# A change to a kernel

A Trainium2 kernel in Tile. Each change is traced through the code before it is run; then its result is given, and at the end why.

## The inputs

The reference program's inputs, by name, type and shape:

~~~text
x: float32 [8192, 32]
src: int32 [262144]
dst: int32 [262144]
edge_attr_32: float32 [262144, 32]
edge_attr_4: float32 [262144, 4]
edge_type_64: int32 [262144]
edge_weight: float32 [262144]
L0_gnn_weight: float32 [64, 32, 32]
L3_gnn_W1: float32 [32, 64]
L3_gnn_b1: float32 [64]
L3_gnn_W2: float32 [64, 256]
L3_gnn_b2: float32 [256]
L3_gnn_si_w0: float32 [8, 8]
L3_gnn_si_w1: float32 [8, 8]
~~~

## The kernel

This version passes the check below. Parts that the changes do not touch are left out, as marked.

~~~python
from contextlib import ExitStack
import numpy as np
import concourse.bacc as bacc
import concourse.bass as bass
import concourse.tile as tile
from concourse import mybir
from concourse._compat import with_exitstack
from concourse.bass_utils import run_bass_kernel_spmd
from concourse.masks import make_identity
FP = mybir.dt.float32
BF = mybir.dt.bfloat16
I32 = mybir.dt.int32
AF = mybir.ActivationFunctionType
OP = mybir.AluOpType
AX = mybir.AxisListType
PSUM = bass.MemoryType.PSUM
DRAM = bass.MemoryType.DRAM
P = 128
N = 8192
E = 262144
D = 32
R = 64
NB = N // P
EPS = 1e-5
ALPHA = 0.25
C110 = 1.0 / np.sqrt(3.0)
SI = 1.0 / np.sqrt(8.0)
TT = E // P
GT = 8
GG = TT // GT
WS = N // GG
WT = 32
LC = 8
NC = E // P
TG = 4
GE = TG * P
NPAD = NB * GE
NSLOT = E + NPAD
NG = NSLOT // GE
SG = 8
NSG = NG // SG
ST = SG * TG
NT = NSLOT // P
W = 40
BC = 16
CH = 64
CC = 512
NCC = P * D // CC
class Flow:
    def __init__(self, tc, engine, name):
        self.e, self.n, self.seen = engine, 0, {}
        self.sem = tc.alloc_semaphore(f"{name}_done")
    def after(self, *marks):
        for sem, n in filter(None, marks):
            if self.seen.get(id(sem), 0) < n:
                self.e.wait_ge(sem, n)
                self.seen[id(sem)] = n
        return self.e
    def mark(self, ins):
        ins.then_inc(self.sem, 1)
        self.n += 1
        self.seen_self = self.n
        return (self.sem, self.n)
class Landing:
    def __init__(self, tc, name):
        self.sem, self.n = tc.alloc_semaphore(name), 0
    def add(self, ins):
        ins.then_inc(self.sem, 16)
        self.n += 16
        return (self.sem, self.n)
    def mark(self):
        return (self.sem, self.n)
MS = 64
RG = 4
NU = N // 8
CB = 256
AW = 41200
@with_exitstack
def in_order(ctx: ExitStack, tc, x, a, w0, w1, b1, w2, si, keep):
    nc = tc.nc
    dram = ctx.enter_context(tc.tile_pool(name="fdram", bufs=1, space=DRAM))
    const = ctx.enter_context(tc.tile_pool(name="fconst", bufs=1))
    pool = ctx.enter_context(tc.tile_pool(name="fps", bufs=1, space=PSUM))
    m = {}
    m["ytab"] = dram.tile([N * R, D], FP, name="fytab")
    m["xtab"] = dram.tile([N, D], FP, name="fxtab")
    m["hist"] = dram.tile([GG + 4, 8, 16], FP, name="fhist")
    m["amat"] = dram.tile([P, NU * 512], FP, name="famat")
    m["cmat"] = dram.tile([P, NU * 512], BF, name="fcmat")
    def sb(name, shape, dt=FP):
        m[name] = const.tile(shape, dt, name="f_" + name)
# ... lines 92 to 104 left out
    m["bank"] = pool.tile([P, 8, 512], FP, name="bank")
    res = keep.tile([P, NB, D], FP, name="x_a")
    m["x_a"] = res
    bad = keep.tile([1, 1], I32, name="bad")
    with tc.tile_critical():
        raw_layers(tc, x, a, w0, w1, b1, w2, si, m, bad)
    return res, bad
def raw_layers(tc, x, a, w0, w1, b1, w2, si, m, bad):
    nc = tc.nc
    PE, V, A, G, S = (Flow(tc, e, n) for e, n in ((nc.tensor, "pe"), (nc.vector, "dve"), (nc.scalar, "act"),
# ... lines 115 to 120 left out
    class Carve:
        def __init__(self, at=0):
            self.at = at
        def __call__(self, *shape, dt=FP, parts=P):
# ... lines 125 to 130 left out
            assert self.at <= AW, self.at
            if len(shape) == 2:
                v = v.rearrange("p (a b) -> p a b", b=shape[1])
            elif len(shape) == 3:
                v = v.rearrange("p (a b c) -> p a b c", b=shape[1], c=shape[2])
            elif len(shape) == 4:
                v = v.rearrange("p (a b c d) -> p a b c d", b=shape[1], c=shape[2], d=shape[3])
            return v
    def load(q, sem, dest, source):
        return Landing(tc, sem).add(q.e.dma_start(dest, source))
    def now(f):
        return (f.sem, f.n)
    def own(f, ins):
        mk = f.mark(ins)
        f.after(mk)
        return mk
    cut = Carve()
    meta_l = cut(P, 32, dt=BF)
# ... lines 149 to 153 left out
    st_c = cut(2, 4, 2, 256, dt=BF)
    xg = cut(4, WT, D)
    oh = cut(2, 16, P)
    win = cut(GG, D)
# ... lines 158 to 184 left out
    x_in = load(A, "ld_xt", xT.rearrange("p j n -> p (j n)"), a["xT"])
    w_ld = Landing(tc, "ld_w0")
    for q in range(4):
        w_in = w_ld.add(S.e.dma_start(w0_s[q * D:(q + 1) * D, :], w0))
# ... lines 189 to 206 left out
    own(G, G.e.affine_select(out=mask, in_=mask, compare_op=OP.is_ge, fill=0.0, base=0,
                             pattern=[[-8, 16], [0, 16]], channel_multiplier=1))
# ... lines 209 to 224 left out
    def beginnings():
        V.after(dst_in, nxt_in, g2)
        own(V, V.e.tensor_tensor(nxt, dsti, nxt, op=OP.is_gt))
# ... lines 228 to 232 left out
        own(V, V.e.tensor_scalar(nxt, dsti, 4, None, op0=OP.arith_shift_right))
# ... lines 234 to 246 left out
        S.after(zm)
        h_ld = Landing(tc, "st_hist")
        for g in (0, GG + 2):
            h_ld.add(S.e.dma_start(hist[g:g + 2].rearrange("g h c -> (g h) c"), z[0:8, 0:32].rearrange("p (h c) -> p h c", c=16)))
# ... lines 251 to 280 left out
        S.after(hm)
        d_ld = Landing(tc, "ld_deg")
        for i in range(4):
            for h in range(2):
# ... lines 285 to 301 left out
        PE.after(vm, g3, *free)
        pm = PE.mark(PE.e.matmul(bank[:, 6, 0:1], upper, pre[:, f, 63:64], start=True, stop=True))
        V.after(pm)
        own(V, V.e.tensor_copy(small[:, 7:8], bank[:, 6, 0:1]))
        own(V, V.e.tensor_scalar(idx, pre[:, 1 - f, :], small[:, 7:8], None, op0=OP.add))
# ... lines 307 to 309 left out
        G.after(im)
        r_ld = Landing(tc, "ld_rec")
        for k in range(64):
            begun["rec"] = r_ld.add(indirect(rg[:, k].rearrange("p s f -> p (s f)"), a["rec"], idx[:, k:k + 1]))
        yield
        own(V, V.e.tensor_reduce(ok[:, 3:4], pre[:, f, :], AX.X, OP.max))
        own(V, V.e.tensor_scalar(ok[:, 0:1], ok[:, 0:1], float(P - 1), None, op0=OP.is_gt))
        own(V, V.e.tensor_scalar(ok[:, 1:2], ok[:, 1:2], 0.0, ok[:, 0:1], op0=OP.is_lt, op1=OP.max))
        own(V, V.e.tensor_scalar(ok[:, 2:3], ok[:, 2:3], 0.0, ok[:, 1:2], op0=OP.is_gt, op1=OP.max))
        om = V.mark(V.e.tensor_scalar(ok[:, 3:4], ok[:, 3:4], float(MS), ok[:, 2:3], op0=OP.is_gt, op1=OP.max))
        PE.after(om)
        pm = PE.mark(PE.e.matmul(bank[0:1, 6, 8:9], ok[:, 3:4], small[:, 1:2], start=True, stop=True))
        yield
        V.after(pm)
        own(V, V.e.tensor_copy(bad, bank[0:1, 6, 8:9]))
        V.after(src_in, row_in)
        begun["row"] = own(V, V.e.scalar_tensor_tensor(row, src, float(R), row, op0=OP.mult, op1=OP.add))
        yield
    def indirect(dest, table, ix):
        return G.e.indirect_dma_start(out=dest, out_offset=None, in_=table,
                                      in_offset=bass.IndirectOffsetOnAxis(ap=ix, axis=0))
    PE.after(x_in, w_in, g1, g3)
    y_ld = [Landing(tc, f"st_y{k}") for k in range(6)]
    freed = [None] * 6
    n = 0
    rest = beginnings()
    for j in range(NB // 4):
        for c in range(4):
            u = (4 * j + c) % 6
            ld = y_ld[u]
            A.after(ld.mark() if ld.n else None)
            V.after(ld.mark() if ld.n else None)
            for q in range(4):
                b = n % 6
                n += 1
                PE.after(freed[b])
                pm = PE.mark(PE.e.matmul(bank[:, b, :], xT[q * D:(q + 1) * D, j, :],
                                         w0_s[q * D:(q + 1) * D, c * 512:(c + 1) * 512], start=True, stop=True))
                Q = V if q == 1 else A
                Q.after(pm)
                o = ys[:, u, q, :]
                freed[b] = Q.mark(Q.e.tensor_copy(o, bank[:, b, :]) if Q is V else Q.e.activation(o, bank[:, b, :], AF.Copy))
            S.after(now(A), now(V))
            ld.add(S.e.dma_start(ytab[j * 4 * P * R:(j + 1) * 4 * P * R, :].rearrange(
                "(q p r) f -> p q (r f)", q=4, p=P)[:, :, c * 512:(c + 1) * 512], ys[:, u]))
            next(rest, None)
    for _ in rest:
        pass
    x_in = load(S, "ld_x", x_a, x.rearrange("(d p) f -> p d f", p=P))
    r0 = begun["row"]
    y_done = [ld.mark() for ld in y_ld]
    g_ld = [Landing(tc, f"gath{k}") for k in range(4)]
    state = {"n": 0}
    taken = [None] * 4
    def gathers(table, ix, s):
        k = state["n"] % 4
        state["n"] += 1
        G.after(taken[k])
        for t in range(WT):
            indirect(xg[:, k, t, :], table[:, :], ix[:, s * WT + t:s * WT + t + 1]).then_inc(g_ld[k].sem, 16)
        g_ld[k].n += 16 * WT
        return k, g_ld[k].mark()
    lnf, lns = m["lnf"], m["lns"]
    x_st = Landing(tc, "st_x")
    ln_last = [None]
    def normalize(l, c, acc, pm, x_in, x_out, x3=None):
        ds = slice(c * LC, (c + 1) * LC)
        y, yc, sq = (lnf[:, k].rearrange("p (d f) -> p d f", f=D) for k in range(3))
        V.after(pm, ln_last[0])
        read = own(V, V.e.tensor_add(y, acc.rearrange("p (d f) -> p d f", f=D), x_in[:, ds, :]))
        own(V, V.e.tensor_reduce(lns[:, 0], y, AX.X, OP.add))
        own(V, V.e.tensor_scalar(lns[:, 1], lns[:, 0], 1.0 / D, None, op0=OP.mult))
        vm = V.mark(V.e.tensor_sub(yc, y, lns[:, 1, :, None].to_broadcast([P, LC, D])))
        A.after(vm)
        V.after(A.mark(A.e.activation(sq, yc, AF.Square)))
        A.after(V.mark(V.e.tensor_reduce(lns[:, 2], sq, AX.X, OP.add)))
        V.after(A.mark(A.e.activation(lns[:, 0], lns[:, 2], AF.Sqrt, bias=eps, scale=1.0 / D)))
        own(V, V.e.reciprocal(lns[:, 3], lns[:, 0]))
        xo = x_out[:, ds, :]
        ln_last[0] = V.mark(V.e.tensor_tensor(xo, yc, lns[:, 3, :, None].to_broadcast([P, LC, D]), op=OP.mult))
        if x3 is not None:
            r1, r2 = y, sq
            V.after(ln_last[0])
            own(V, V.e.tensor_copy(x3[:, ds, 0:D], xo))
            own(V, V.e.tensor_sub(r1, xo, x3[:, ds, 0:D]))
            own(V, V.e.tensor_copy(x3[:, ds, D:2 * D], r1))
            own(V, V.e.tensor_sub(r2, r1, x3[:, ds, D:2 * D]))
            ln_last[0] = V.mark(V.e.tensor_copy(x3[:, ds, 2 * D:], r2))
        if l == 2:
            S.after(ln_last[0])
            x_st.add(S.e.dma_start(xtab.rearrange("(d p) f -> p d f", p=P)[:, ds, :], xo))
        return read
    def windows(c, acc, free):
        d0 = c * LC
        todo = []
        for j in [0, 1, 2, 3, -2, -1, 4]:
            lo, hi = 0, LC
            while 4 * (d0 + lo) + j < 0:
                lo += 1
            while 4 * (d0 + hi - 1) + j >= GG:
                hi -= 1
            if lo < hi:
                todo.append((j, lo, hi))
        wv = win.rearrange("p (d j) f -> p d j f", j=4)
        PE.after(*free)
        for n, (j, lo, hi) in enumerate(todo):
            g0 = 4 * (d0 + lo) + j
            ins = PE.e.matmul(acc[:, lo * D:hi * D].rearrange("p (d f) -> p d f", f=D),
                              shift[:, P - WS * j:2 * P - WS * j], wv[:, g0 // 4:g0 // 4 + hi - lo, g0 % 4, :],
                              start=(n == 0), stop=(n == len(todo) - 1))
        return PE.mark(ins)
    def ready(c):
        return min(GG, 4 * (LC * (c + 1) - 1) + 5)
    def one_hot(o, t, n):
        return V.e.tensor_tensor(o, iota[:, None, :].to_broadcast([P, n, P]),
                                 rel[:, t:t + n, None].to_broadcast([P, n, P]), op=OP.is_equal)
    def slots():
# ... lines 427 to 432 left out
        V.e.tensor_scalar(holdi, srci, 7, None, op0=OP.arith_shift_right)
        own(V, V.e.tensor_tensor(key, key, node[:, :, None].to_broadcast([P, 64, MS]), op=OP.subtract))
        own(V, V.e.tensor_scalar(key, key, 0.0, 1000.0, op0=OP.not_equal, op1=OP.mult))
        own(V, V.e.tensor_scalar(srci, srci, 127, None, op0=OP.bitwise_and))
# ... lines 437 to 442 left out
        for f, dest in ((0, meta_l), (1, meta_k), (2, meta_w)):
            for k4 in range(8):
# ... lines 445 to 447 left out
                for k in range(4):
                    kp = 4 * k4 + k
                    ins = PE.e.transpose(bank[:, 3 + b, k * P:(k + 1) * P],
                                         rg[:, 2 * kp:2 * kp + 2, :, f].rearrange("p h s -> p (h s)"), ident)
                pm = PE.mark(ins)
                A.after(pm)
                free[b] = A.mark(A.e.activation(dest[:, :, 4 * k4:4 * k4 + 4].rearrange("p n k -> p k n"),
                                                bank[:, 3 + b, :].rearrange("p (k n) -> p k n", n=P), AF.Copy))
        return now(A)
    oh_used = [None, None]
    bank_free = [None, None]
    st_ld = [Landing(tc, f"st_m{k}") for k in range(2)]
    w_up = [None]
    units = [0]
    def matrices(i):
        b, pp, k0 = i % 2, i // 2, 16 * (i % 2)
        WB = 24
# ... lines 465 to 475 left out
                                      w_ps[:, wo:wo + 16, None].to_broadcast([P, 16, 64]), op=OP.mult))
        PE.after(vm)
        for q in range(4):
            bk = 3 + 2 * (units[0] % 2)
            PE.after(bank_free[units[0] % 2])
            for j in range(4):
                for h in range(2):
                    hs_ = slice(64 * h, 64 * h + 64)
                    ins = PE.e.matmul(bank[:, bk + h, :].rearrange("p (c s j) -> p c s j", s=64, j=4)[:, :, :, j],
                                      oh_l[hs_, b, 4 * q + j, :], oh_k[hs_, b, 4 * q + j], start=True, stop=True)
            pm = PE.mark(ins)
            A.after(pm, st_ld[b].mark() if q == 0 and st_ld[b].n else None)
            A.e.activation(st_c[:, b, q], bank[:, bk:bk + 2, 0:256], AF.Copy)
            bank_free[units[0] % 2] = am = A.mark(A.e.activation(st_a[:, b, q], bank[:, bk:bk + 2, 256:512], AF.Copy))
            units[0] += 1
        oh_used[b] = pm
        S.after(am)
        st_ld[b].add(S.e.dma_start(amat[:, 2048 * i:2048 * (i + 1)], st_a[:, b].rearrange("p u h c -> p (u h c)")))
        st_ld[b].add(S.e.dma_start(cmat[:, 2048 * i:2048 * (i + 1)], st_c[:, b].rearrange("p u h c -> p (u h c)")))
    NS = TT // WT
    oh_free = [None, None]
    agg_free = [freed[0], freed[0]]
    acc_free = [None]
    G.after(r0, *y_done)
    V.after(*y_done)
    PE.after(*freed)
    FIRST = 2
    made = 0
    done = 0
    per = 512 // D
    for s in range(NS):
        if s == FIRST - 1:
            V.after(slots(), x_in)
        k, landed = gathers(ytab, row, s)
        g0 = s * WT // GT
        for h in range(2):
            V.after(oh_free[h])
            om = V.mark(one_hot(oh[:, h], s * WT + 16 * h, 16))
            PE.after(landed, om)
            for t in range(16):
                g = (s * WT + 16 * h + t) // GT
                bk = (g // per) % 2
                if t % GT == 0 and g % per == 0:
                    PE.after(agg_free[bk])
                c = g % per
                ins = PE.e.matmul(bank[:, bk, c * D:(c + 1) * D], oh[:, h, t, :], xg[:, k, 16 * h + t, :],
                                  start=(t % GT == 0), stop=(t % GT == GT - 1))
            oh_free[h] = pm = PE.mark(ins)
        taken[k] = pm
        g += 1
        if g % per == 0:
            A.after(pm)
            agg_free[bk] = am = A.mark(A.e.activation(win[:, g - per:g, :].rearrange("p g f -> p (g f)"),
                                                      bank[:, bk, :], AF.Copy))
            while done < NB // LC and ready(done) <= g:
                pm = windows(done, bank[:, 2, 0:LC * D], (acc_free[0], am))
                acc_free[0] = normalize(0, done, bank[:, 2, 0:LC * D], pm, x_a, x_b)
                done += 1
        if s >= FIRST:
            upto = min(CB, (s - FIRST + 1) * CB // (NS - FIRST - 1))
            while made < upto:
                matrices(made)
                made += 1
    stored = [ld.mark() for ld in st_ld]
    cut = Carve()
    buf = [cut(16384), cut(16384)]
    x3 = cut(NB, 3 * D, dt=BF)
    sums = cut(2, 512)
    end = (now(PE), now(V), now(A), *stored)
    S.after(*end)
    V.after(now(PE), now(A))
    A.after(now(PE), now(V))
    buf_free = [None, None]
    m_ld = [Landing(tc, f"ld_m{k}") for k in range(2)]
    seq = [(1, c) for c in range(32)] + [(2, c) for c in range(16)]
    land = {}
    def bring(n):
        if n < len(seq):
            l, c = seq[n]
            b = n % 2
            S.after(buf_free[b])
            if l == 1:
                land[n] = m_ld[b].add(S.e.dma_start(buf[b], amat[:, c * 16384:(c + 1) * 16384]))
            else:
                land[n] = m_ld[b].add(S.e.dma_start(buf[b].bitcast(BF), cmat[:, c * 32768:(c + 1) * 32768]))
    bring(0)
    bring(1)
# ... lines 563 to 568 left out
    def turn(l, c, n, am):
# ... lines 570 to 574 left out
        for d in range(nb):
            ins = PE.e.matmul(bank[:, 2 + o, (d0 + d) * D:(d0 + d + 1) * D], sums[0:kk, n % 2, d * P:(d + 1) * P],
                              stack[0:kk, :], start=True, stop=True)
        sum_free[n % 2] = pm = PE.mark(ins)
        if d0 + nb == LC:
            out_free[o] = normalize(l, c * nb // LC, bank[:, 2 + o, 0:LC * D], pm, x_b if l == 1 else x_a,
                                    x_a if l == 1 else x_b, x3 if l == 1 else None)
            outs[0] += 1
    for n, (l, c) in enumerate(seq):
        b = n % 2
        nn = 256 if l == 1 else 512
        if n == 32:
            turn(*pend)
            pend = None
            PE.after(ln_last[0])
        PE.after(land[n], sum_bank[b])
        mv = (buf[b] if l == 1 else buf[b].bitcast(BF)).rearrange("p (u h s j) -> p s u h j", h=2, s=64, j=4)
        for s in range(64):
            if l == 1:
                q = s % 4
                ins = PE.e.matmul(bank[q * D:(q + 1) * D, b, 0:256].rearrange("p (u h j) -> p u h j", h=2, j=4),
                                  x_b[:, s, :], mv[:, s], start=(s < 4), stop=(s >= 60), tile_position=(0, q * D))
            else:
                ins = PE.e.matmul(bank[0:96, b, 0:512].rearrange("p (u h j) -> p u h j", h=2, j=4),
                                  x3[:, s, :], mv[:, s], start=(s == 0), stop=(s == 63))
        buf_free[b] = pm = PE.mark(ins)
        bring(n + 2)
        kk = 128 if l == 1 else 96
        A.after(pm, sum_free[b])
        sum_bank[b] = am = A.mark(A.e.activation(
            sums[0:kk, b, 0:nn].rearrange("p (u j h) -> p u h j", h=2, j=4),
            bank[0:kk, b, 0:nn].rearrange("p (u h j) -> p u h j", h=2, j=4), AF.Copy))
        if pend:
            turn(*pend)
        pend = (l, c, n, am)
    turn(*pend)
    cut = Carve()
    xg = cut(4, WT, D)
    win = cut(GG, D)
    free = [now(PE), now(V), now(A)]
    taken[:] = [None] * 4
    G.after(*free)
    w1_s = cut(64)
    b1_s = cut(1)
    w2_s = cut(256)
    hs = cut(3, 512)
    si_s, sis = cut(P), cut(P)
    z = cut(NB, D)
    zx = cut(2, P)
    ef = cut(3, 2, 512)
    sh = cut(3, WT, 4)
    a0 = cut(2, WT, 16)
    vs = cut(WT, 8, 3)
    a1 = cut(WT, 8)
    vm = cut(2, WT, 3, 8)
    MW = 344
    NP, NO = 5, 5
    p = cut(NP, 4, MW)
    pr = cut(2, 4, 64)
    red = cut(2, 4, 8)
    oh = cut(NO, 4, P)
    r1 = cut(24)
    S.after(*free)
    V.after(*free)
    c_ld = Landing(tc, "ld_c")
    for q in range(4):
        c_ld.add(S.e.dma_start(w1_s[q * D:(q + 1) * D, :], w1))
    c_ld.add(S.e.dma_start(b1_s[0:64], b1))
    c_ld.add(S.e.dma_start(w2_s[0:65], w2))
    zm = V.mark(V.e.memset(si_s, 0.0))
    for k in range(3):
        hm = V.mark(V.e.memset(hs[64:65, k], 1.0))
    S.after(zm)
    for q in range(4):
        c_in = c_ld.add(S.e.dma_start(si_s[q * D:(q + 1) * D, q * D:(q + 1) * D], si))
    e_ld = [Landing(tc, f"ld_ef{k}") for k in range(3)]
    s_ld = [Landing(tc, f"ld_sh{k}") for k in range(3)]
    ef_free, sh_free = [None] * 3, [None] * 3
    NQ = TT // 4
    G.after(x_st.mark())
    batch = {}
    def fetch(s):
        k = s % 3
        S.after(ef_free[k], sh_free[k])
        e_in = e_ld[k].add(S.e.dma_start(ef[:, k], a["ea32"][:, 2 * s:2 * s + 2, :]))
        s_in = s_ld[k].add(S.e.dma_start(sh[:, k].rearrange("p t c -> p (t c)"),
                                         a["ea4"][:, 4 * s * WT:4 * (s + 1) * WT]))
        batch[s] = dict(e=e_in, s=s_in)
    def factors(s):
        k, landed = gathers(xtab, src, s)
        b = batch[s]
        b["xg"] = k
        shv = sh[:, s % 3]
        u = s % 2
        V.after(b["s"])
        sm = V.mark(V.e.tensor_scalar(shv, shv, ALPHA, None, op0=OP.mult))
        V.after(landed, sm)
        xv = xg[:, k]
        v = xv[:, :, 8:].rearrange("p t (i m) -> p t i m", m=3)
        vmk = V.mark(V.e.tensor_tensor(vs, v, shv[:, :, None, 1:4].to_broadcast([P, WT, 8, 3]), op=OP.mult))
        V.e.tensor_tensor(a0[:, u, :, 0:8], xv[:, :, 0:8], shv[:, :, 0:1].to_broadcast([P, WT, 8]), op=OP.mult)
        V.e.tensor_tensor(vm[:, u].rearrange("p t m i -> p t i m"), v,
                          shv[:, :, None, 0:1].to_broadcast([P, WT, 8, 3]), op=OP.mult)
        V.after(vmk)
        rm = V.mark(V.e.tensor_reduce(a1, vs, AX.X, OP.add))
        V.after(rm)
        b["f"] = V.mark(V.e.tensor_scalar(a0[:, u, :, 8:16], a1, float(C110), None, op0=OP.mult))
    V.after(c_in)
    V.after(V.mark(V.e.tensor_scalar(sis, si_s, float(SI), None, op0=OP.mult)))
    fetch(0)
    fetch(1)
    fetch(2)
    PE.after(*free)
    A.after(*free)
    sv = (V.sem, V.n)
    zf = [None, None]
    for j in range(NB // 4):
        xv = x_b[:, 4 * j:4 * j + 4, :].rearrange("p d f -> p (d f)")
        u = j % 2
        PE.after(zf[u])
        tm = PE.mark(PE.e.transpose(bank[:, 3 + u, 0:P], xv, ident))
        A.after(tm)
        am = A.mark(A.e.activation(zx[:, u], bank[:, 3 + u, 0:P], AF.Copy))
        PE.after(am, sv)
        pm = PE.mark(PE.e.matmul(bank[:, 5 + u, 0:P], zx[:, u], sis, start=True, stop=True))
        V.after(pm)
        zf[u] = zm = V.mark(V.e.tensor_add(z[:, 4 * j:4 * j + 4, :].rearrange("p d f -> p (d f)"),
                                           bank[:, 5 + u, 0:P], xv))
    PE.after(*zf)
    A.after(c_in, hm)
    h_free = zm
    w_free = [zm, zm]
    agg_free = [zm, zm]
    quad = {}
    w_mark = {}
    nxt = [0]
    done = 0
    def w_bank():
        k = nxt[0] % 2
        nxt[0] += 1
        return k, bank[:, 3 + 2 * k:5 + 2 * k, :].rearrange("p b (h c) -> p (b h) c", c=256)
    def hidden(q):
        s, r = q // 8, q % 4
        k = s % 3
        PE.after(batch[s]["e"], quad.get(q - 1, {}).get("h", h_free))
        pm = PE.mark(PE.e.matmul(bank[0:64, 2, :], w1_s[r * D:(r + 1) * D, :],
                                 ef[r * D:(r + 1) * D, k, (q % 8) // 4, :], start=True, stop=True))
        if q % 8 == 7:
            ef_free[k] = pm
        A.after(pm, quad.get(q - 3, {}).get("w"))
        quad[q] = dict(h=A.mark(A.e.activation(hs[0:64, q % 3], bank[0:64, 2, :], AF.Relu, bias=b1_s[0:64])))
    factors(0)
    PE.after(c_in)
    hidden(0)
    for q in range(NQ + 4):
# ... lines 730 to 739 left out
        if 0 <= c < NQ:
            g = c // 2
            PE.after(quad[c + 2]["v"], agg_free[g % 2] if c % 2 == 0 else None)
            for t in range(4):
                ins = PE.e.matmul(bank[:, g % 2, 0:MW], oh[:, c % NO, t, :], p[:, c % NP, t, :],
                                  start=(c % 2 == 0 and t == 0), stop=(c % 2 == 1 and t == 3))
            quad[c]["a"] = PE.mark(ins)
        prev = (V.sem, V.n)
        if q % 8 == 6 and q // 8 + 1 < NS:
            s = q // 8 + 1
            factors(s)
        V.after(prev)
        if q < NQ:
            V.after(batch[q // 8]["f"])
        V.after(quad.get(q - NP, {}).get("a"))
        ins = None
        if 0 <= q - 2 < NQ:
            c = q - 2
            ins = V.e.tensor_tensor(p[:, c % NP, :, 320:344].rearrange("p t (o m) -> p t o m", m=3),
                                    red[:, c % 2, :, :, None].to_broadcast([P, 4, 8, 3]),
                                    sh[:, (c // 8) % 3, (c % 8) * 4:(c % 8) * 4 + 4, None, 1:4].to_broadcast([P, 4, 8, 3]),
                                    op=OP.mult)
        if 0 <= q - 1 < NQ:
            ins = V.e.tensor_reduce(red[:, (q - 1) % 2], pr[:, (q - 1) % 2].rearrange("p t (o i) -> p t o i", i=8),
                                    AX.X, OP.add)
        if q < NQ:
            k, wp = quad[q]["k"]
            s, u = q // 8, (q // 8) % 2
            qs = slice((q % 8) * 4, (q % 8) * 4 + 4)
            pq = p[:, q % NP]
            V.after(quad[q]["w"])
            V.e.tensor_tensor(pr[:, q % 2].rearrange("p t (o i) -> p t o i", i=8),
                              wp[:, :, 128:192].rearrange("p t (o i) -> p t o i", i=8),
                              xg[:, batch[s]["xg"], qs, None, 0:8].to_broadcast([P, 4, 8, 8]), op=OP.mult)
            V.e.tensor_tensor(pq[:, :, 0:128].rearrange("p t (o k) -> p t o k", k=16),
                              wp[:, :, 0:128].rearrange("p t (o k) -> p t o k", k=16),
                              a0[:, u, qs, None, :].to_broadcast([P, 4, 8, 16]), op=OP.mult)
            for mm in range(3):
                V.e.tensor_tensor(pq[:, :, 128 + 64 * mm:192 + 64 * mm].rearrange("p t (o i) -> p t o i", i=8),
                                  wp[:, :, 192:256].rearrange("p t (o i) -> p t o i", i=8),
                                  vm[:, u, qs, mm, None, :].to_broadcast([P, 4, 8, 8]), op=OP.mult)
            ins = one_hot(oh[:, q % NO], 4 * q, 4)
        if ins is not None:
            d = V.mark(ins)
            if q < NQ + 2:
                quad.setdefault(q, {})["v"] = d
            if q < NQ:
                w_free[k] = d
                if q % 8 == 7:
                    taken[batch[s]["xg"]] = d
            if 0 <= q - 2 < NQ and (q - 2) % 8 == 7:
                s = (q - 2) // 8
                sh_free[s % 3] = d
                if s + 3 < NS:
                    fetch(s + 3)
        c = q - 3
        if 0 <= c < NQ and c % 2 == 1:
            g = c // 2
            V.after(quad[c]["a"])
            V.e.tensor_reduce(win[:, g, 0:8], bank[:, g % 2, 0:128].rearrange("p (o k) -> p o k", k=16), AX.X, OP.add)
            rm = V.mark(V.e.tensor_reduce(r1, bank[:, g % 2, 128:320].rearrange("p (mo i) -> p mo i", i=8), AX.X, OP.add))
            V.after(rm)
            gm = V.mark(V.e.tensor_tensor(win[:, g, 8:].rearrange("p (o m) -> p o m", m=3),
                                          bank[:, g % 2, 320:344].rearrange("p (o m) -> p o m", m=3),
                                          r1.rearrange("p (m o) -> p o m", o=8), op=OP.add))
            agg_free[g % 2] = gm
            while done < NB // LC and ready(done) <= g + 1:
                k, wp = w_bank()
                acc = bank[:, 3 + 2 * k, 0:LC * D]
                w_free[k] = normalize(3, done, acc, windows(done, acc, (w_free[k], gm)), z, x_a)
                done += 1
@with_exitstack
def any_order(ctx: ExitStack, tc, x, src, dst, ea32, ea4, et, ew, w0, w1, b1, w2, si, out):
    nc = tc.nc
    V, A, G, T = nc.vector, nc.scalar, nc.gpsimd, nc.tensor
    dram = ctx.enter_context(tc.tile_pool(name="dram", bufs=1, space=DRAM))
    const = ctx.enter_context(tc.tile_pool(name="const", bufs=1))
    recs = dram.tile([NSLOT, W], FP, name="recs")
    ytab = dram.tile([N * R, D], FP, name="ytab")
    xtabs = [dram.tile([N, D], FP, name=f"xtab{i}") for i in range(3)]
    parts = [dram.tile([NG, P, D], FP, name=f"parts{i}") for i in range(4)]
    ident = const.tile([P, P], FP, name="ident")
    make_identity(nc, ident)
    iota_n = const.tile([P, P], FP, name="iota_n")
    G.iota(iota_n, pattern=[[1, P]], base=0, channel_multiplier=0, allow_small_or_imprecise_dtypes=True)
    iota_p = const.tile([P, 1], FP, name="iota_p")
    G.iota(iota_p, pattern=[[0, 1]], base=0, channel_multiplier=1, allow_small_or_imprecise_dtypes=True)
    eps = const.tile([P, 1], FP, name="eps")
    V.memset(eps, EPS)
    ones_f = const.tile([P, P], FP, name="ones_f")
    V.memset(ones_f, 1.0)
    gsel = const.tile([P, 5, NB], FP, name="gsel")
    with ExitStack() as ph:
        big = ph.enter_context(tc.tile_pool(name="big", bufs=1))
        wk = ph.enter_context(tc.tile_pool(name="wk", bufs=2))
        rp = ph.enter_context(tc.tile_pool(name="rp", bufs=3))
        ps = ph.enter_context(tc.tile_pool(name="ps", bufs=1, space=PSUM))
        dst_i = big.tile([P, NC], I32, name="dst_i")
        nc.sync.dma_start(dst_i, dst.rearrange("(p c) -> p c", p=P))
        src_i = big.tile([P, NC], I32, name="src_i")
        A.dma_start(src_i, src.rearrange("(p c) -> p c", p=P))
        et_i = big.tile([P, NC], I32, name="et_i")
        A.dma_start(et_i, et.rearrange("(p c) -> p c", p=P))
        ew_s = big.tile([P, NC], FP, name="ew_s")
        nc.sync.dma_start(ew_s, ew.rearrange("(p c) -> p c", p=P))
        bk_i = big.tile([P, NC], I32, name="bk_i")
        V.tensor_scalar(bk_i, dst_i, 7, None, op0=OP.arith_shift_right)
        bk = big.tile([P, NC], BF, name="bk")
        V.tensor_copy(bk, bk_i)
        lo_i = big.tile([P, NC], I32, name="lo_i")
        V.tensor_scalar(lo_i, dst_i, 127, None, op0=OP.bitwise_and)
        cnt = big.tile([P, NB], FP, name="cnt")
        for b in range(NB):
            eq = wk.tile([P, NC], BF, name="eq")
            V.tensor_scalar(eq, bk, float(b), None, op0=OP.is_equal, op1=OP.add, accum_out=cnt[:, b:b + 1])
        upper = big.tile([P, P], FP, name="upper")
        V.tensor_scalar(upper, iota_n, iota_p, None, op0=OP.is_gt)
        upper_b = big.tile([P, P], BF, name="upper_b")
        V.tensor_copy(upper_b, upper)
        ones_b = big.tile([P, P], BF, name="ones_b")
        V.memset(ones_b, 1.0)
        def groups_of(shape, n, name):
            i = big.tile(shape, I32, name=name + "_i")
            V.tensor_scalar(i, n, float(GE - 1), None, op0=OP.add)
            j = big.tile(shape, I32, name=name + "_j")
            V.tensor_scalar(j, i, GE.bit_length() - 1, None, op0=OP.arith_shift_right)
            f = big.tile(shape, FP, name=name)
            V.tensor_copy(f, j)
            return f
        nb_ps = ps.tile([NB, P], FP, name="pa")
        T.matmul(nb_ps, cnt, ones_f, start=True, stop=True)
        pg = groups_of([NB, P], nb_ps, "pg")
        gs_ps = ps.tile([P, NB], FP, name="pa")
        T.matmul(gs_ps, pg, upper[:NB, :NB], start=True, stop=True)
        gstart = big.tile([P, NB], FP, name="gstart")
        V.tensor_copy(gstart, gs_ps)
        ge_ps = ps.tile([P, NB], FP, name="pa")
        T.matmul(ge_ps, pg, ident[:NB, :NB], start=True, stop=True)
        gend = big.tile([P, NB], FP, name="gend")
        V.tensor_add(gend, gstart, ge_ps)
        gid = big.tile([P, 5], FP, name="gid")
        G.iota(gid, pattern=[[P, 5]], base=0, channel_multiplier=1, allow_small_or_imprecise_dtypes=True)
        for c in range(5):
            lt = big.tile([P, NB], FP, name="lt")
            V.tensor_scalar(lt, gend, gid[:, c:c + 1], None, op0=OP.is_gt)
            V.scalar_tensor_tensor(gsel[:, c, :], gstart, gid[:, c:c + 1], lt, op0=OP.is_le, op1=OP.mult)
        nn_ps = ps.tile([P, 1], FP, name="pa")
        cnt2 = big.tile([P, NB, 2], FP, name="cnt2")
        V.tensor_copy(cnt2, cnt[:, :, None].to_broadcast([P, NB, 2]))
        T.matmul(nn_ps, cnt2.rearrange("p b h -> p (b h)"), ones_f[:, :1], start=True, stop=True)
        pn = big.tile([P, 2], FP, name="pn")
# ... lines 891 to 893 left out
        half = big.tile([P, NB, 2], FP, name="half")
        G.iota(half, pattern=[[2, NB], [0, 2]], base=0, channel_multiplier=0, allow_small_or_imprecise_dtypes=True)
        par_i = big.tile([P, 1], I32, name="par_i")
        G.iota(par_i, pattern=[[0, 1]], base=0, channel_multiplier=1)
        par_j = big.tile([P, 1], I32, name="par_j")
        V.tensor_scalar(par_j, par_i, 1, None, op0=OP.bitwise_and)
        par = big.tile([P, 1], FP, name="par")
        V.tensor_copy(par, par_j)
        even = big.tile([P, 1], FP, name="even")
        V.tensor_scalar(even, par, -1.0, 1.0, op0=OP.mult, op1=OP.add)
        m2 = big.tile([P, P], FP, name="m2")
        V.tensor_scalar(m2, half.rearrange("p b h -> p (b h)"), iota_p, even, op0=OP.is_gt, op1=OP.mult)
        pre_ps = ps.tile([P, 2], FP, name="pa")
        T.matmul(pre_ps, m2, pn, start=True, stop=True)
        pre = big.tile([P, 2], FP, name="pre")
        V.tensor_copy(pre, pre_ps)
        tot_ps = ps.tile([P, 1], FP, name="pa")
        T.matmul(tot_ps, even.to_broadcast([P, P]), pn[:, 0:1], start=True, stop=True)
        sc = big.tile([P, 8], FP, name="sc")
# ... lines 913 to 915 left out
        bix = big.tile([P, 1], FP, name="bix")
# ... lines 917 to 919 left out
        V.tensor_scalar(s_(4), s_(3), float(GE), s_(2), op0=OP.mult, op1=OP.add)
# ... lines 921 to 923 left out
        jv = big.tile([P, half_ge], FP, name="jv")
        G.iota(jv, pattern=[[1, half_ge]], base=0, channel_multiplier=0, allow_small_or_imprecise_dtypes=True)
        V.tensor_scalar(s_(7), par, float(half_ge), None, op0=OP.mult)
        jw = big.tile([P, half_ge], FP, name="jw")
        V.tensor_scalar(jw, jv, s_(7), None, op0=OP.add)
        used = big.tile([P, half_ge], FP, name="used")
        V.tensor_scalar(used, jw, s_(1), s_(6), op0=OP.is_lt, op1=OP.mult)
        ppos = big.tile([P, half_ge], I32, name="ppos")
        V.scalar_tensor_tensor(ppos, jw, s_(5), used, op0=OP.add, op1=OP.add)
        prec = big.tile([P, W], FP, name="prec")
        V.memset(prec, 0.0)
        V.memset(prec[:, 2:3], float(P))
        def scatter(pos, rec):
            st = G.indirect_dma_start(
                out=recs[:, :], out_offset=bass.IndirectOffsetOnAxis(ap=pos, axis=0), in_=rec, in_offset=None)
            tc.declare_no_dep(st.ins, group="recs", reason="each edge has a row of its own")
            tc.add_to_no_dep_group("recs", st.ins)
        iota_b = big.tile([P, NB, BC], BF, name="iota_b")
        G.iota(iota_b, pattern=[[1, NB], [0, BC]], base=0, channel_multiplier=0, allow_small_or_imprecise_dtypes=True)
        before = big.tile([P, BC, BC], BF, name="before")
        V.tensor_tensor(before, iota_n[:, :BC, None].to_broadcast([P, BC, BC]),
                        iota_n[:, None, :BC].to_broadcast([P, BC, BC]), op=OP.is_gt)
        w0_s = big.tile([D, R * D], FP, name="w0_s")
        nc.sync.dma_start(w0_s, w0)
        x_t = big.tile([P, NB, D], FP, name="x_t")
        A.dma_start(x_t, x.rearrange("(j p) d -> p j d", p=P))
        def table(j):
            tp = ps.tile([D, P], FP, name="pt")
            T.transpose(tp, x_t[:, j, :], ident)
            xT = wk.tile([D, P], FP, name="xT")
            A.activation(xT, tp, AF.Copy)
            yp = ps.tile([P, R * D], FP, name="py")
            for k in range(4):
                T.matmul(yp[:, k * 512:(k + 1) * 512], xT, w0_s[:, k * 512:(k + 1) * 512], start=True, stop=True)
            ys = wk.tile([P, R * D], FP, name="ys")
            A.activation(ys, yp, AF.Copy)
            nc.sync.dma_start(ytab[j * P * R:(j + 1) * P * R, :].rearrange("(p r) d -> p (r d)", p=P), ys)
        run = wk.tile([P, NB], FP, name="run")
        V.tensor_scalar(run, gstart, float(GE), None, op0=OP.mult)
        ea32_v = ea32.rearrange("(p c) d -> p c d", p=P)
        ea4_v = ea4.rearrange("(p c) d -> p c d", p=P)
        for ch in range(NC // CH):
            cs = slice(ch * CH, (ch + 1) * CH)
            e32 = rp.tile([P, CH, D], FP, name="e32", bufs=2)
            nc.sync.dma_start(e32, ea32_v[:, cs, :])
            e4 = rp.tile([P, CH, 4], FP, name="e4", bufs=2)
            A.dma_start(e4, ea4_v[:, cs, :])
            rec = rp.tile([P, CH, W], FP, name="rec")
# ... lines 972 to 979 left out
            pw = wk.tile([P, nk, BC, BC], BF, name="pw")
# ... lines 981 to 985 left out
            pos = wk.tile([P, nk, BC], FP, name="pos")
            V.tensor_reduce(pos, pw, AX.X, OP.add)
            sel = wk.tile([P, nk, BC], FP, name="sel")
            for k in range(nk):
                oh = wk.tile([P, NB, BC], BF, name="oh")
                V.tensor_tensor(oh, iota_b, bkc[:, k, None, :].to_broadcast([P, NB, BC]), op=OP.is_equal)
                s = wk.tile([P, NB], BF, name="s")
                with nc.allow_low_precision(reason="whole numbers up to 16"):
                    V.tensor_reduce(s, oh, AX.X, OP.add)
                pp = ps.tile([P, 2, NB], FP, name="pp", bufs=2)
                T.matmul(pp[:, 0], upper_b, s, start=True, stop=True)
                T.matmul(pp[:, 1], ones_b, s, start=True, stop=True)
                base = wk.tile([P, NB], FP, name="base")
                V.tensor_add(base, run, pp[:, 0])
                nrun = wk.tile([P, NB], FP, name="run")
                V.tensor_add(nrun, run, pp[:, 1])
                run = nrun
                pr = wk.tile([P, NB, BC], FP, name="pr")
                V.tensor_tensor(pr, oh, base[:, :, None].to_broadcast([P, NB, BC]), op=OP.mult)
                V.tensor_reduce(sel[:, k], pr.rearrange("p b c -> p c b"), AX.X, OP.add)
            posi = wk.tile([P, CH], I32, name="posi", bufs=3)
# ... lines 1007 to 1009 left out
            for k in range(2):
                table(2 * ch + k)
        for k in range(half_ge):
            scatter(ppos[:, k:k + 1], prec)
    keep = ctx.enter_context(tc.tile_pool(name="keep", bufs=1))
    meta = keep.tile([P, NT, 4], FP, name="meta")
    xa = keep.tile([NB, P * D], FP, name="xa")
    xb = keep.tile([NB, P * D], FP, name="xb")
    nc.sync.dma_start(xa, x.rearrange("(b n) d -> b (n d)", b=NB))
    recs_v = recs.rearrange("(g p t) w -> p g (t w)", p=P, t=TG)
    def gather(dest, table, idx):
        G.indirect_dma_start(out=dest, out_offset=None, in_=table,
                             in_offset=bass.IndirectOffsetOnAxis(ap=idx, axis=0))
    def layer(l, table, x_in, x_out):
        with ExitStack() as ph:
            sb = ph.enter_context(tc.tile_pool(name=f"sb{l}", bufs=2))
            pst = ph.enter_context(tc.tile_pool(name=f"ps{l}", bufs=1, space=PSUM))
            if l == 3:
                w1_s = sb.tile([P, TG, 64], FP, name="w1_s", bufs=1)
# ... lines 1029 to 1031 left out
                b1_s = sb.tile([64, 1], FP, name="b1_s", bufs=1)
                nc.sync.dma_start(b1_s, b1)
                w2_s = sb.tile([65, 256], FP, name="w2_s", bufs=1)
                nc.sync.dma_start(w2_s, w2)
                hts = []
                for k in range(3):
                    h = sb.tile([65, TG, P], FP, name=f"h{k}", bufs=1)
                    V.memset(h[64:65], 1.0)
                    hts.append(h)
            for g in range(NSG):
                ts = slice(g * ST, (g + 1) * ST)
                gs = slice(g * SG, (g + 1) * SG)
                if l in (0, 3):
                    rc = sb.tile([P, ST, W], FP, name="rc", bufs=3)
# ... lines 1046 to 1048 left out
                idx = sb.tile([P, ST], I32, name="idx", bufs=3)
                V.tensor_copy(idx, meta[:, ts, 1 if l == 0 else 0])
                xg = sb.tile([P, ST, D], FP, name="xg", bufs=3)
                for t in range(ST):
                    gather(xg[:, t, :], table[:, :], idx[:, t:t + 1])
                if l == 1:
                    msg = sb.tile([P, ST, D], FP, name="msg")
                    V.tensor_tensor(msg, xg, meta[:, ts, 3:4].to_broadcast([P, ST, D]), op=OP.mult)
                elif l == 3:
                    msg = edge_products(sb, pst, g, rc, xg, w1_s, b1_s, w2_s, hts)
                else:
                    msg = xg
                agg = pst.tile([P, SG, D], FP, name="agg", bufs=2)
                for q in range(SG):
                    oh = sb.tile([P, TG, P], FP, name="oh", bufs=4)
# ... lines 1064 to 1068 left out
                ag = sb.tile([P, SG, D], FP, name="ag")
                A.activation(ag, agg, AF.Copy)
                A.dma_start(parts[l][gs].rearrange("g n d -> n g d"), ag)
        with ExitStack() as ph:
            sb = ph.enter_context(tc.tile_pool(name=f"ln{l}", bufs=2))
            pst = ph.enter_context(tc.tile_pool(name=f"lnps{l}", bufs=2, space=PSUM))
            pv = parts[l].rearrange("g n d -> g (n d)")
            if l == 3:
                si_s = sb.tile([P, P], FP, name="si_s", bufs=1)
# ... lines 1078 to 1080 left out
                sis = sb.tile([P, P], FP, name="sis", bufs=1)
                V.tensor_scalar(sis, si_s, float(SI), None, op0=OP.mult)
            for c in range(NCC):
                cs = slice(c * CC, (c + 1) * CC)
                nn = CC // D
                pt = sb.tile([P, 5, CC], FP, name="pt")
                nc.sync.dma_start(pt[:, 0:4, :], pv[0:4 * P, cs].rearrange("(a p) f -> p a f", p=P))
                A.dma_start(pt[0:NG - 4 * P, 4, :], pv[4 * P:, cs])
                acc = pst.tile([NB, CC], FP, name="acc")
# ... lines 1090 to 1092 left out
                y = sb.tile([NB, nn, D], FP, name="y")
                yf = y.rearrange("b n d -> b (n d)")
                V.tensor_add(yf, acc, x_in[:, cs])
                if l == 3:
                    xt_p = pst.tile([P, 4, NB], FP, name="xt_p")
                    for q in range(4):
                        T.transpose(xt_p[:, q, :], x_in[:, c * CC + q * P:c * CC + (q + 1) * P], ident[:NB, :NB])
                    xt = sb.tile([P, 4, NB], FP, name="xt")
                    A.activation(xt, xt_p, AF.Copy)
                    sip = pst.tile([NB, CC], FP, name="sip")
# ... lines 1103 to 1105 left out
                st = sb.tile([NB, 4, nn], FP, name="st")
                V.tensor_reduce(st[:, 0], y, AX.X, OP.add)
                V.tensor_scalar(st[:, 1], st[:, 0], 1.0 / D, None, op0=OP.mult)
                yc = sb.tile([NB, nn, D], FP, name="yc")
                V.tensor_sub(yc, y, st[:, 1, :, None].to_broadcast([NB, nn, D]))
                sq = sb.tile([NB, nn, D], FP, name="sq")
                A.activation(sq, yc, AF.Square)
                V.tensor_reduce(st[:, 2], sq, AX.X, OP.add)
                sd = sb.tile([NB, nn], FP, name="sd")
# ... lines 1115 to 1120 left out
    def edge_products(sb, pst, g, rc, xg, w1_s, b1_s, w2_s, hts):
        sh = sb.tile([P, ST, 4], FP, name="sh")
        V.tensor_scalar(sh, rc[:, :, 4:8], ALPHA, None, op0=OP.mult)
        shc = sb.tile([P, ST, 3], FP, name="shc")
        V.tensor_scalar(shc, rc[:, :, 5:8], float(ALPHA * C110), None, op0=OP.mult)
        v = xg[:, :, 8:].rearrange("p t (i m) -> p t i m", m=3)
        a0 = sb.tile([P, ST, 16], FP, name="a0")
        V.tensor_tensor(a0[:, :, 0:8], xg[:, :, 0:8], sh[:, :, 0:1].to_broadcast([P, ST, 8]), op=OP.mult)
        vs = sb.tile([P, ST, 8, 3], FP, name="vs")
        V.tensor_tensor(vs, v, shc[:, :, None, :].to_broadcast([P, ST, 8, 3]), op=OP.mult)
        V.tensor_reduce(a0[:, :, 8:16], vs, AX.X, OP.add)
        vm = sb.tile([P, ST, 3, 8], FP, name="vm")
        V.tensor_tensor(vm.rearrange("p t m i -> p t (m i)").rearrange("p t (m i) -> p t i m", i=8), v,
                        sh[:, :, None, 0:1].to_broadcast([P, ST, 8, 3]), op=OP.mult)
        msg = sb.tile([P, ST, D], FP, name="msg")
        red = sb.tile([P, ST, 4, 8], FP, name="red")
        ea = sb.tile([P, ST * D], FP, name="ea")
        A.activation(ea.rearrange("p (t f) -> p t f", f=D), rc[:, :, 8:], AF.Copy)
        for q in range(SG):
            qs = slice(q * TG, (q + 1) * TG)
            ef_p = pst.tile([P, P], FP, name="ef_p")
            T.transpose(ef_p, ea[:, q * P:(q + 1) * P], ident)
            ef = sb.tile([P, P], FP, name="ef")
            A.activation(ef, ef_p, AF.Copy)
            h_p = pst.tile([64, TG, P], FP, name="h_p")
            for t in range(TG):
                T.matmul(h_p[:, t, :], w1_s[:, t, :], ef, start=True, stop=True)
            h = hts[(g * SG + q) % len(hts)]
            A.activation(h[0:64], h_p, AF.Relu, bias=b1_s)
            w_p = pst.tile([P, TG, 256], FP, name="w_p", bufs=2)
            for t in range(TG):
                T.matmul(w_p[:, t, :], h[:, t, :], w2_s, start=True, stop=True)
            p0 = sb.tile([P, TG, 8, 16], FP, name="p0")
# ... lines 1154 to 1156 left out
            p1 = sb.tile([P, TG, 4, 64], FP, name="p1")
            V.tensor_tensor(p1[:, :, 0].rearrange("p t (o i) -> p t o i", i=8),
                            w_p[:, :, 128:192].rearrange("p t (o i) -> p t o i", i=8),
                            xg[:, qs, None, 0:8].to_broadcast([P, TG, 8, 8]), op=OP.mult)
            for m in range(3):
                V.tensor_tensor(p1[:, :, 1 + m].rearrange("p t (o i) -> p t o i", i=8),
# ... lines 1163 to 1165 left out
        tm = sb.tile([P, ST, 8, 3], FP, name="tm")
        V.tensor_tensor(tm, red[:, :, 0, :, None].to_broadcast([P, ST, 8, 3]),
                        sh[:, :, None, 1:4].to_broadcast([P, ST, 8, 3]), op=OP.mult)
        V.tensor_tensor(msg[:, :, 8:].rearrange("p t (o m) -> p t o m", m=3), tm,
                        red[:, :, 1:4, :].rearrange("p t m o -> p t o m"), op=OP.add)
        return msg
    layer(0, ytab, xa, xb)
    layer(1, xtabs[0], xb, xa)
# ... lines 1174 to 1176 left out
def gnn_kernel(ctx: ExitStack, tc, x, src, dst, ea32, ea4, et, ew, w0, w1, b1, w2, si, laid, out):
    nc = tc.nc
    keep = ctx.enter_context(tc.tile_pool(name="result", bufs=1))
    res, bad = in_order(tc, x, laid, w0, w1, b1, w2, si, keep)
    n_bad = nc.values_load(bad[0:1, 0:1], min_val=0, max_val=P)
    with tc.If(n_bad == 0) as fits:
        nc.sync.dma_start(out.rearrange("(d p) f -> p d f", p=P), res)
    with fits.Else():
        any_order(tc, x, src, dst, ea32, ea4, et, ew, w0, w1, b1, w2, si, out)
def kernel(**inputs):
# ... lines 1187 to 1202 left out
    laid = {k: arrays[k].reshape(TT, P).T for k in ("src", "dst", "et")}
    laid["nxt"] = np.append(arrays["dst"][1:], arrays["dst"][-1:]).reshape(TT, P).T
    laid["xT"] = arrays["x"].reshape(NB // 4, 4, P, D).transpose(1, 3, 0, 2).reshape(P, N // 4)
    rec = np.stack([arrays["src"], arrays["dst"], arrays["ew"].view(np.int32)], axis=1)
    rec = np.concatenate([rec, np.tile(np.array([0, N, 0], np.int32), (MS, 1))]).view(np.float32).reshape(-1, RG * 3)
# ... lines 1208 to 1213 left out
    args = [nc.dram_tensor(k, v.shape, mybir.dt.from_np(v.dtype), kind="ExternalInput").ap()
            for k, v in arrays.items()]
    more = {k[5:]: nc.dram_tensor(k, v.shape, mybir.dt.from_np(v.dtype), kind="ExternalInput").ap()
            for k, v in laid.items()}
    out = nc.dram_tensor("out_x", (N, D), FP, kind="ExternalOutput").ap()
    with tile.TileContext(nc) as tc:
        gnn_kernel(tc, *args, more, out)
    r = run_bass_kernel_spmd(nc, [arrays | laid], core_ids=[0])
    return r.results[0]["out_x"]
~~~

## The check

Each version is built for the chip and then run in the instruction-level simulator with its race detector on. The run must end, and the outputs must be finite and agree with the reference within bounds. A version can fail by a data race, a semaphore race, a deadlock, NaN or inf, wrong values, a read of memory that it has not written, or a refusal by the build. The simulator fills memory that was never written with NaN and refuses most reads of bytes that still belong to an earlier tile. Tile gives a tile its slot at its first write; tiles of one tag take their slots in the order in which the code first writes them, while other ready work may be reordered; a deadlock over slots is found when the kernel is built.

## Change 1, to the kernel above

~~~diff
--- before.py
+++ after.py
@@ -359,6 +359,8 @@
     r0 = begun["row"]
     y_done = [ld.mark() for ld in y_ld]
     g_ld = [Landing(tc, f"gath{k}") for k in range(4)]
+    LAG = 8
+    under_way = []
     state = {"n": 0}
     taken = [None] * 4
     def gathers(table, ix, s):
@@ -366,8 +368,11 @@
         state["n"] += 1
         G.after(taken[k])
         for t in range(WT):
+            if t % 4 == 0 and len(under_way) >= LAG:
+                G.after(under_way[-LAG])
             indirect(xg[:, k, t, :], table[:, :], ix[:, s * WT + t:s * WT + t + 1]).then_inc(g_ld[k].sem, 16)
-        g_ld[k].n += 16 * WT
+            g_ld[k].n += 16
+            under_way.append(g_ld[k].mark())
         return k, g_ld[k].mark()
     lnf, lns = m["lnf"], m["lns"]
     x_st = Landing(tc, "st_x")
~~~

### Trace

1. The diff, hunk by hunk.
 - Hunk 1 adds `LAG = 8` and `under_way = []`, Python bookkeeping only.
 - Hunk 2 adds, in `gathers`, `G.after(under_way[-LAG])` before every fourth gather. It moves the count from `g_ld[k].n += 16 * WT` to `g_ld[k].n += 16` per gather, and appends each mark. It touches the four semaphores `gath0..3` and the gpsimd queue. No buffer, PSUM bank, tag, shape or index changes.

2. Does the count still agree? The old code added 16*32 = 512 per call. The new code adds 16 thirty-two times, again 512. The returned `g_ld[k].mark()` therefore has the same value: 512 for the first use of slot 0, 1024 for the second. `PE.after(landed, om)` and `V.after(landed, sm)` wait for the same totals as before.

3. What are the first trips? For s=0, k=0: at t=0 the list length is 0 and at t=4 it is 4, so neither waits. At t=8 the length is 8 and `under_way[-8]` is entry 0, (`gath0`, 16). At t=12 it is entry 4, (`gath0`, 80); at t=28, entry 20, (`gath0`, 336). For s=1, k=1: at t=0 the length is 32 and the entry is 24, (`gath0`, 400); at t=4 it is entry 28, (`gath0`, 464); at t=8, entry 32, (`gath1`, 16). The index is always in range because of the length test.

4. Can the added wait hang? Every waited mark belongs to a gather issued earlier on the same gpsimd stream, so its increments need nothing after the wait. At s=4, `G.after(taken[0])` waits on a matmul mark, as before. The tensor engine then needs only gathers already issued. No cycle appears.

5. Who can satisfy the wait at t=8? Gathers 0 to 7 were each issued with `.then_inc(g_ld[k].sem, 16)`, all on `gath0`, and nothing between them waits for a landing. The wait is `wait_ge(gath0, 16)` with up to 128 increments outstanding. The Trainium skill's DMA page says that a SWDGE transfer posts +1 from each of 16 engines that finish independently. It also says that two transfers in flight on one semaphore can fill the count before the earlier one has landed. The value 16 can thus be reached by a mixture, for example eight +1s from gather 0 and eight from gather 1. Different increments can meet this wait.

6. Does queue order settle it? All are issued from gpsimd, but the same skill page says that nothing orders DMAs across the 16 engines and that an intermediate value does not tell which bytes landed. Issue order gives no unique set of increments for 16, 80 or 336.

7. Does a middle trip behave differently? At s=5, k=1, `taken[1]` has been waited for, so `gath1` holds at least 512 before the new gathers. At t=8 the wait is for 512+16 = 528, with eight new gathers outstanding on `gath1`. The mixture recurs. At the last batch, s=63 with k=3, t=28 waits for entry 20 of its 32, while entries 21 to 27 are in flight on `gath3`. The pattern holds there too.

8. Do the printed waits elsewhere have this form? `w_in`, `c_in` and `begun["rec"]` are taken from the last `add` of their sets. `y_ld[u]` and `st_ld[b]` are waited for at everything issued so far. `m_ld[b]` gets a new load only after `buf_free[b]`, which follows the landing. The old `landed` was a full total of 32 gathers, with the slot refilled only after `taken[k]`. These waits need all outstanding increments on their semaphore; the new wait needs a strict part of them. The uses of `d_ld` are left out and are not relied on.

9. Does any data depend on the ambiguous wait? `xg[:, k, t, :]` is read only after the full `landed` total, and slot reuse stays guarded by `taken[k]`. Values and memory order are unaffected; the early wait only throttles issue. So no data race or wrong value follows, only the semaphore ambiguity.

10. Weighing. Counts, indices, liveness and data order close. The remaining fault is the partial wait on a semaphore shared by eight gathers in flight. It occurs on the first call at t=8, on every schedule. A race detector that examines semaphores should report it there, so the forecast is a semaphore race. What stays uncertain is whether the detector treats gathers on one gpsimd queue as completing in order.

Verdict before the run: it fails with a semaphore race (chance of passing: 17 in 100).

### Result

The version failed with a semaphore race.

~~~text
SemaphoreRace: Pool (I-2009) waits for semaphore $121 gath0 >= 16, which can be met by Pool (I-1985) (incremented it to 16) and also by Pool (I-2006) (incremented it to 128): on hardware the wait may pass after either.
~~~

## Trying a fix

Step 5 found it: `gath0 >= 16` is the wait at t=8; I-1985 is gather 0's increment to 16 and I-2006 likely gather 7's to 128. Each group of four needs a semaphore free of other outstanding gathers, awaited at its full total; consumers need all four marks.

~~~diff
--- before.py
+++ after.py
@@ -369,10 +369,10 @@
         G.after(taken[k])
         for t in range(WT):
-            if t % 4 == 0 and len(under_way) >= LAG:
-                G.after(under_way[-LAG])
-            indirect(xg[:, k, t, :], table[:, :], ix[:, s * WT + t:s * WT + t + 1]).then_inc(g_ld[k].sem, 16)
-            g_ld[k].n += 16
-            under_way.append(g_ld[k].mark())
-        return k, g_ld[k].mark()
+            if t % 4 == 0 and len(under_way) >= LAG // 4:
+                G.after(under_way[-(LAG // 4)])
+            mk = g_ld[(t // 4) % 4].add(indirect(xg[:, k, t, :], table[:, :], ix[:, s * WT + t:s * WT + t + 1]))
+            if t % 4 == 3:
+                under_way.append(mk)
+        return k, under_way[-4:]
     lnf, lns = m["lnf"], m["lns"]
     x_st = Landing(tc, "st_x")
@@ -517,5 +517,5 @@
             V.after(oh_free[h])
             om = V.mark(one_hot(oh[:, h], s * WT + 16 * h, 16))
-            PE.after(landed, om)
+            PE.after(*landed, om)
             for t in range(16):
                 g = (s * WT + 16 * h + t) // GT
@@ -674,5 +674,5 @@
         V.after(b["s"])
         sm = V.mark(V.e.tensor_scalar(shv, shv, ALPHA, None, op0=OP.mult))
-        V.after(landed, sm)
+        V.after(*landed, sm)
         xv = xg[:, k]
         v = xv[:, :, 8:].rearrange("p t (i m) -> p t i m", m=3)
~~~

At t=8 the wait becomes gath0 >= 64, the whole of group 0, with only group 1 outstanding, on gath1. Each semaphore returns four groups later, after its previous group was awaited. The new risk is that PE or V may wait after the next batch has begun to increment; those increments follow the counted ones, so they are safe. Each semaphore still ends at 128 calls * 512 / 4 = 16384, and waits look only backwards, so a pass is likely. Chance of passing: 88 in 100.

The patched version passed the check.

The pass confirms that the partial wait was the fault. The patch cures it: each group's full total is awaited before its semaphore returns, though the patched version was not run on a chip. The throttle stays but is tighter: a group of four waits for the whole of the group two before it, where the change waited only up to that group's first gather, so at most eight gathers are in flight. The three edits were tested only together.

## Why change 1 failed

For a wait for at least a count, an increment not counted is safe when ordered after the wait or after the counted ones. The Trainium skill's DMA page leaves gathers in flight together unordered across engines, so neither held. Before the change, the gathers were awaited only at a batch's full total, 512 more per use of a slot, which was refilled only after `taken[k]`.

On a chip the early wait would only throttle less than intended. The code still has consumers wait for the full `landed` total, and refills wait for `taken[k]`, so no data depends on it; only the checker objects (not run on a chip).

The trace in hindsight. The forecast was right, and by the real cause; step 5 decided it. The counts of steps 2, 3 and 7 hold when recounted. The waited entries are multiples of 4, so every added wait is partial, as step 7's pattern suggests. The open doubt of step 10, whether gathers on one gpsimd queue count as completing in order, is settled for the checker only as to this wait: their increments on one semaphore do not count as landing in order. The patched version leaves the gathers of a group unordered and passes because a wait counts the whole group, and the next group on that semaphore is issued only after the counted one was awaited. Step 8 set `d_ld` aside as left out.

To carry over. When a change adds a wait on a DMA semaphore, check that every increment it does not count is ordered after the wait or after the increments it counts. Where neither holds, as with several DMAs in flight on one semaphore and a value below their total, a mixture of them can meet the wait.
